# Layer 2 pipeline: laying of finished groups on the Pool engine, and the order of the closing matmuls and transposes in a Tensor engine step

A Trainium2 kernel in raw Bass, reviewed for correctness before it was run.

## The reference

~~~python
import numpy as np
import jax
import jax.numpy as jnp
def _softmax(x, axis=-1):
    return jax.nn.softmax(x, axis=axis)
def _gelu(x):
    return jax.nn.gelu(x, approximate=True)
def _silu(x):
    return jax.nn.silu(x)
def _sigmoid(x):
    return jax.nn.sigmoid(x)
def _layernorm(x, axis=-1, eps=1e-05):
    m = jnp.mean(x, axis=axis, keepdims=True)
    v = jnp.var(x, axis=axis, keepdims=True)
    return (x - m) / jnp.sqrt(v + eps)
def _scatter_add(tgt, idx, src, axis=0):
    return tgt.at[idx].add(src)
def _segment_sum(src, seg, n):
    return jax.ops.segment_sum(src, seg, n)
kernel_name = 'mk_conv_preact_d4_conv_nhwc128_r2_9e0c8b'
def setup_inputs(seed: int=0):
    np.random.seed(seed)
    _w = jnp.asarray
    def _rec_inputs():
        import jax
        import jax.numpy as jnp
        _gk = jax.random.key(seed)
        x = 7.22e-05 + 1 * jax.random.normal(jax.random.fold_in(_gk, 1), (1, 128, 128, 64), jnp.float32)
        return x
    x = _rec_inputs()
    def _L0_conv_setup():
        import jax, jax.numpy as jnp
        import numpy as np
        D_PAIR = 64
        N_HEAD = 4
        D_HID = 32
        SCALING = 1.0 / np.sqrt(D_HID)
        def _layernorm(x, gamma, beta, eps=1e-05):
            mu = jnp.mean(x, axis=-1, keepdims=True)
            var = jnp.var(x, axis=-1, keepdims=True)
            return (x - mu) * jax.lax.rsqrt(var + eps) * gamma + beta
        key = jax.random.key(seed)
        ks = jax.random.split(key, 12)
        B, L = (1, 128)
        s = 0.02
        return {'pair': jax.random.normal(ks[0], (B, L, L, D_PAIR), dtype=jnp.float32), 'gamma': jnp.ones((D_PAIR,), jnp.float32), 'beta': jnp.zeros((D_PAIR,), jnp.float32), 'Wq': jax.random.normal(ks[1], (D_PAIR, N_HEAD * D_HID), jnp.float32) * s, 'Wk': jax.random.normal(ks[2], (D_PAIR, N_HEAD * D_HID), jnp.float32) * s, 'Wv': jax.random.normal(ks[3], (D_PAIR, N_HEAD * D_HID), jnp.float32) * s, 'Wb': jax.random.normal(ks[4], (D_PAIR, N_HEAD), jnp.float32) * s, 'Wg': jax.random.normal(ks[5], (D_PAIR, N_HEAD * D_HID), jnp.float32) * s, 'bg': jnp.ones((N_HEAD * D_HID,), jnp.float32), 'Wo': jax.random.normal(ks[6], (N_HEAD * D_HID, D_PAIR), jnp.float32) * s, 'bo': jnp.zeros((D_PAIR,), jnp.float32)}
    _L0_conv_all = _L0_conv_setup()
    _L0_conv_in = {k: v for k, v in _L0_conv_all.items() if k in ('gamma', 'beta', 'Wq', 'Wk', 'Wv', 'Wb', 'Wg', 'bg', 'Wo', 'bo')}
    del _L0_conv_all
    def _L1_conv_setup():
        import jax, jax.numpy as jnp
        import numpy as np
        DIM = 64
        QK = 64
        HEADS = 8
        NWIN = 8
        KVWIN = 4
        TOPK = 4
        SCALE = QK ** (-0.5)
        key = jax.random.key(seed)
        ks = jax.random.split(key, 7)
        N, H, W = (4, 128, 128)
        x = jax.random.normal(ks[0], (N, H, W, DIM), jnp.float32)
        qkv_w = jax.random.normal(ks[1], (2 * QK + DIM, DIM), jnp.float32) * 0.02
        qkv_b = jnp.zeros((2 * QK + DIM,), jnp.float32)
        wo_w = jax.random.normal(ks[2], (DIM, DIM), jnp.float32) * 0.02
        wo_b = jnp.zeros((DIM,), jnp.float32)
        dw_w = jax.random.normal(ks[3], (3, 3, 1, DIM), jnp.float32) * 0.1
        dw_b = jnp.zeros((DIM,), jnp.float32)
        return {'x': x, 'qkv_w': qkv_w, 'qkv_b': qkv_b, 'wo_w': wo_w, 'wo_b': wo_b, 'dw_w': dw_w, 'dw_b': dw_b}
    _L1_conv_all = _L1_conv_setup()
    _L1_conv_in = {k: v for k, v in _L1_conv_all.items() if k in ('qkv_w', 'qkv_b', 'wo_w', 'wo_b', 'dw_w', 'dw_b')}
    del _L1_conv_all
    def _L2_conv_setup():
        import jax, jax.numpy as jnp
        import numpy as np
        T0, T1 = (0.0, 0.2)
        NUM_STEPS = 8
        def _build_A(pt, k):
            B, N, P, D = pt.shape
            x = pt - pt.mean(axis=-1, keepdims=True)
            x = x / (pt.std(axis=-1, ddof=1, keepdims=True) + 1e-06)
            corr = jnp.einsum('bnpd,bnqd->bnpq', x, x) / (D - 1 + 1e-06)
            kk = min(k + 1, P)
            _, idx = jax.lax.top_k(corr, kk)
            bi = jnp.arange(B)[:, None, None, None]
            ni = jnp.arange(N)[None, :, None, None]
            pi = jnp.arange(P)[None, None, :, None]
            mask = jnp.zeros_like(corr).at[bi, ni, pi, idx].set(1.0)
            A = corr * mask
            A = 0.5 * (A + jnp.swapaxes(A, -1, -2))
            A = A + jnp.eye(P, dtype=A.dtype)
            deg = jnp.clip(A.sum(-1), 1e-06, None)
            dinv = deg ** (-0.5)
            return dinv[..., :, None] * A * dinv[..., None, :]
        def _rhs(A, L, theta_w, alpha_raw, x):
            alpha = jnp.minimum(jax.nn.softplus(alpha_raw), 2.0)
            diff = alpha * jnp.einsum('bnpr,bnrd->bnpd', L, x)
            react = jnp.einsum('bnpr,bnrd->bnpd', A, x) @ theta_w.T
            return diff + react
        def _odeint(A, theta_w, alpha_raw, y0):
            P = A.shape[-1]
            L = jnp.eye(P, dtype=A.dtype) - A
            h = jnp.asarray((T1 - T0) / NUM_STEPS, y0.dtype)
            f = lambda y: _rhs(A, L, theta_w, alpha_raw, y)
            def step(y, _):
                k1 = f(y)
                k2 = f(y + 0.5 * h * k1)
                k3 = f(y + 0.5 * h * k2)
                k4 = f(y + h * k3)
                return (y + h / 6.0 * (k1 + 2 * k2 + 2 * k3 + k4), None)
            y, _ = jax.lax.scan(step, y0, None, length=NUM_STEPS)
            return y
        key = jax.random.key(seed)
        k1, k2 = jax.random.split(key, 2)
        B, N, P, D = (16, 128, 32, 64)
        patch_tokens = jax.random.normal(k1, (B, N, P, D), dtype=jnp.float32)
        theta_w = jax.random.normal(k2, (D, D), dtype=jnp.float32) * 0.05
        alpha_raw = jnp.full((1,), 0.1, dtype=jnp.float32)
        return {'patch_tokens': patch_tokens, 'theta_w': theta_w, 'alpha_raw': alpha_raw, 'k': 8}
    _L2_conv_all = _L2_conv_setup()
    _L2_conv_in = {k: v for k, v in _L2_conv_all.items() if k in ('theta_w', 'alpha_raw')}
    del _L2_conv_all
    def _L3_conv_setup():
        import jax, jax.numpy as jnp
        import numpy as np
        B, N, DIN, DOUT = (16, 64, 64, 64)
        key = jax.random.key(seed)
        k = jax.random.split(key, 4)
        scale_w = 1.0 / np.sqrt(DIN)
        return {'X': jax.random.normal(k[0], (B, N, N, DIN), dtype=jnp.float32), 'Ws': jax.random.normal(k[1], (15, DIN, DOUT), dtype=jnp.float32) * scale_w, 'Wm': jax.random.normal(k[2], (DOUT, DOUT), dtype=jnp.float32) * (1.0 / np.sqrt(DOUT)), 'bm': jax.random.normal(k[3], (DOUT,), dtype=jnp.float32) * 0.01}
    _L3_conv_all = _L3_conv_setup()
    _L3_conv_in = {k: v for k, v in _L3_conv_all.items() if k in ('Ws', 'Wm', 'bm')}
    del _L3_conv_all
    return {'x': x, 'L0_conv_gamma': _L0_conv_in['gamma'], 'L0_conv_beta': _L0_conv_in['beta'], 'L0_conv_Wq': _L0_conv_in['Wq'], 'L0_conv_Wk': _L0_conv_in['Wk'], 'L0_conv_Wv': _L0_conv_in['Wv'], 'L0_conv_Wb': _L0_conv_in['Wb'], 'L0_conv_Wg': _L0_conv_in['Wg'], 'L0_conv_bg': _L0_conv_in['bg'], 'L0_conv_Wo': _L0_conv_in['Wo'], 'L0_conv_bo': _L0_conv_in['bo'], 'L1_conv_qkv_w': _L1_conv_in['qkv_w'], 'L1_conv_qkv_b': _L1_conv_in['qkv_b'], 'L1_conv_wo_w': _L1_conv_in['wo_w'], 'L1_conv_wo_b': _L1_conv_in['wo_b'], 'L1_conv_dw_w': _L1_conv_in['dw_w'], 'L1_conv_dw_b': _L1_conv_in['dw_b'], 'L2_conv_theta_w': _L2_conv_in['theta_w'], 'L2_conv_alpha_raw': _L2_conv_in['alpha_raw'], 'L3_conv_Ws': _L3_conv_in['Ws'], 'L3_conv_Wm': _L3_conv_in['Wm'], 'L3_conv_bm': _L3_conv_in['bm']}
def reference(x, L0_conv_gamma, L0_conv_beta, L0_conv_Wq, L0_conv_Wk, L0_conv_Wv, L0_conv_Wb, L0_conv_Wg, L0_conv_bg, L0_conv_Wo, L0_conv_bo, L1_conv_qkv_w, L1_conv_qkv_b, L1_conv_wo_w, L1_conv_wo_b, L1_conv_dw_w, L1_conv_dw_b, L2_conv_theta_w, L2_conv_alpha_raw, L3_conv_Ws, L3_conv_Wm, L3_conv_bm):
    import jax
    import jax.numpy as jnp
    def _L0_conv_ref(pair, gamma, beta, Wq, Wk, Wv, Wb, Wg, bg, Wo, bo):
        import jax, jax.numpy as jnp
        import numpy as np
        D_PAIR = 64
        N_HEAD = 4
        D_HID = 32
        SCALING = 1.0 / np.sqrt(D_HID)
        def _layernorm(x, gamma, beta, eps=1e-05):
            mu = jnp.mean(x, axis=-1, keepdims=True)
            var = jnp.var(x, axis=-1, keepdims=True)
            return (x - mu) * jax.lax.rsqrt(var + eps) * gamma + beta
        B, L = pair.shape[:2]
        x = _layernorm(pair, gamma, beta)
        q = (x @ Wq).reshape(B, L, L, N_HEAD, D_HID) * SCALING
        k = (x @ Wk).reshape(B, L, L, N_HEAD, D_HID)
        v = (x @ Wv).reshape(B, L, L, N_HEAD, D_HID)
        bias = x @ Wb
        gate = jax.nn.sigmoid(x @ Wg + bg)
        attn = jnp.einsum('bijhd,bikhd->bijkh', q, k)
        attn = attn + bias[:, None]
        attn = jax.nn.softmax(attn, axis=-2)
        out = jnp.einsum('bijkh,bikhd->bijhd', attn, v).reshape(B, L, L, N_HEAD * D_HID)
        out = gate * out
        return out @ Wo + bo
    def _L1_conv_ref(x, qkv_w, qkv_b, wo_w, wo_b, dw_w, dw_b):
        import jax, jax.numpy as jnp
        import numpy as np
        DIM = 64
        QK = 64
        HEADS = 8
        NWIN = 8
        KVWIN = 4
        TOPK = 4
        SCALE = QK ** (-0.5)
        N, H, W, C = x.shape
        J = NWIN
        h = H // J
        ckv = QK + DIM
        xr = x.reshape(N, J, h, W, C)
        qkv = jnp.einsum('njhwc,oc->njhwo', xr, qkv_w) + qkv_b
        q = qkv[..., :QK]
        kv = qkv[..., QK:]
        q_win = jax.lax.stop_gradient(q.mean((2, 3)))
        logits = jnp.einsum('nic,njc->nij', q_win * SCALE, q_win)
        _, topk_idx = jax.lax.top_k(logits, TOPK)
        kvp = kv.reshape(N, J, KVWIN, h // KVWIN, KVWIN, W // KVWIN, ckv).mean((3, 5))
        kvp = kvp.reshape(N, J, KVWIN * KVWIN, ckv)
        fkv = kvp[jnp.arange(N)[:, None, None], topk_idx]
        kf = fkv[..., :QK]
        vf = fkv[..., QK:]
        dh = QK // HEADS
        dv = DIM // HEADS
        kw2 = TOPK * KVWIN * KVWIN
        kf = kf.reshape(N, J, kw2, HEADS, dh)
        vf = vf.reshape(N, J, kw2, HEADS, dv)
        qp = q.reshape(N, J, h * W, HEADS, dh)
        attn = jnp.einsum('npqmd,npkmd->npmqk', qp * SCALE, kf)
        out = jnp.einsum('npmqk,npkmd->npqmd', attn, vf)
        out = out.reshape(N, H, W, DIM)
        v_glob = kv[..., QK:].reshape(N, H, W, DIM)
        g = jax.lax.conv_general_dilated(v_glob, dw_w, window_strides=(1, 1), padding='SAME', feature_group_count=DIM, dimension_numbers=('NHWC', 'HWIO', 'NHWC')) + dw_b
        out = out + g
        out = jnp.einsum('nhwc,oc->nhwo', out, wo_w) + wo_b
        return out
    def _L2_conv_ref(patch_tokens, theta_w, alpha_raw, k):
        import jax, jax.numpy as jnp
        import numpy as np
        T0, T1 = (0.0, 0.2)
        NUM_STEPS = 8
        def _build_A(pt, k):
            B, N, P, D = pt.shape
            x = pt - pt.mean(axis=-1, keepdims=True)
            x = x / (pt.std(axis=-1, ddof=1, keepdims=True) + 1e-06)
            corr = jnp.einsum('bnpd,bnqd->bnpq', x, x) / (D - 1 + 1e-06)
            kk = min(k + 1, P)
            _, idx = jax.lax.top_k(corr, kk)
            bi = jnp.arange(B)[:, None, None, None]
            ni = jnp.arange(N)[None, :, None, None]
            pi = jnp.arange(P)[None, None, :, None]
            mask = jnp.zeros_like(corr).at[bi, ni, pi, idx].set(1.0)
            A = corr * mask
            A = 0.5 * (A + jnp.swapaxes(A, -1, -2))
            A = A + jnp.eye(P, dtype=A.dtype)
            deg = jnp.clip(A.sum(-1), 1e-06, None)
            dinv = deg ** (-0.5)
            return dinv[..., :, None] * A * dinv[..., None, :]
        def _rhs(A, L, theta_w, alpha_raw, x):
            alpha = jnp.minimum(jax.nn.softplus(alpha_raw), 2.0)
            diff = alpha * jnp.einsum('bnpr,bnrd->bnpd', L, x)
            react = jnp.einsum('bnpr,bnrd->bnpd', A, x) @ theta_w.T
            return diff + react
        def _odeint(A, theta_w, alpha_raw, y0):
            P = A.shape[-1]
            L = jnp.eye(P, dtype=A.dtype) - A
            h = jnp.asarray((T1 - T0) / NUM_STEPS, y0.dtype)
            f = lambda y: _rhs(A, L, theta_w, alpha_raw, y)
            def step(y, _):
                k1 = f(y)
                k2 = f(y + 0.5 * h * k1)
                k3 = f(y + 0.5 * h * k2)
                k4 = f(y + h * k3)
                return (y + h / 6.0 * (k1 + 2 * k2 + 2 * k3 + k4), None)
            y, _ = jax.lax.scan(step, y0, None, length=NUM_STEPS)
            return y
        A = _build_A(jax.lax.stop_gradient(patch_tokens), k)
        alpha_scalar = alpha_raw.reshape(())
        y = _odeint(A, theta_w, alpha_scalar, patch_tokens)
        return jax.nn.relu(y)
    def _L3_conv_ref(X, Ws, Wm, bm):
        import jax, jax.numpy as jnp
        import numpy as np
        B, N, DIN, DOUT = (16, 64, 64, 64)
        Bb, Nn = (X.shape[0], X.shape[1])
        L = lambda v, i: v @ Ws[i - 1]
        diag_part = jnp.diagonal(X, axis1=1, axis2=2).transpose(0, 2, 1)
        sum_of_rows = X.mean(axis=2)
        sum_of_cols = X.mean(axis=1)
        sum_diag_part = diag_part.mean(axis=1)
        sum_all = sum_of_rows.mean(axis=1)
        ret = L(X, 10) + L(X.transpose(0, 2, 1, 3), 11)
        ret = ret + (L(sum_of_rows, 6) + L(sum_of_cols, 8) + L(diag_part, 12))[:, :, None, :]
        ret = ret + (L(sum_of_rows, 7) + L(sum_of_cols, 9) + L(diag_part, 13))[:, None, :, :]
        ret = ret + 2.0 * L(sum_diag_part, 14)[:, None, None, :]
        diag_term = L(diag_part, 1) + L(sum_of_rows, 3) + L(sum_of_cols, 4) + (L(sum_diag_part, 2) + L(sum_all, 5))[:, None, :]
        eye = jnp.eye(Nn, dtype=X.dtype)
        ret = ret + diag_term[:, :, None, :] * eye[None, :, :, None]
        return jax.nn.relu(ret @ Wm + bm)
    def _gn(v, G=32, eps=1e-05):
        B_, H_, W_, C_ = v.shape
        g = v.reshape(B_, H_, W_, G, C_ // G)
        m = jnp.mean(g, axis=(1, 2, 4), keepdims=True)
        s = jnp.var(g, axis=(1, 2, 4), keepdims=True)
        return ((g - m) / jnp.sqrt(s + eps)).reshape(v.shape)
    def _ln_c(v, eps=1e-06):
        m = jnp.mean(v, axis=-1, keepdims=True)
        s = jnp.var(v, axis=-1, keepdims=True)
        return (v - m) / jnp.sqrt(s + eps)
    def _ln_t(v, eps=1e-05):
        m = jnp.mean(v, axis=-1, keepdims=True)
        s = jnp.var(v, axis=-1, keepdims=True)
        return (v - m) / jnp.sqrt(s + eps)
    def _to_tokens(v):
        B_, H_, W_, C_ = v.shape
        return v.reshape(B_, H_ * W_, C_)
    def _from_tokens(t, like):
        return t.reshape(like.shape)
    x = x + _L0_conv_ref(_gn(x), L0_conv_gamma, L0_conv_beta, L0_conv_Wq, L0_conv_Wk, L0_conv_Wv, L0_conv_Wb, L0_conv_Wg, L0_conv_bg, L0_conv_Wo, L0_conv_bo)
    x = x + _L1_conv_ref(_gn(x), L1_conv_qkv_w, L1_conv_qkv_b, L1_conv_wo_w, L1_conv_wo_b, L1_conv_dw_w, L1_conv_dw_b)
    x = x + _L2_conv_ref(_gn(x), L2_conv_theta_w, L2_conv_alpha_raw, 8)
    x = x + _L3_conv_ref(_gn(x), L3_conv_Ws, L3_conv_Wm, L3_conv_bm)
    return x
_drawn_inputs = setup_inputs
def setup_inputs(seed=0):
    import zlib
    import numpy as np
    out = dict(_drawn_inputs(seed))
    spreads = {'L0_conv_gamma': (1.0, 0.6),
     'L0_conv_beta': (0.0, 0.8),
     'L0_conv_bg': (1.0, 0.6),
     'L0_conv_bo': (0.0, 0.1),
     'L1_conv_qkv_b': (0.0, 0.8),
     'L1_conv_wo_b': (0.0, 0.8),
     'L1_conv_dw_b': (0.0, 2.0)}
    factors = {'L0_conv_Wq': 8.0,
     'L0_conv_Wk': 8.0,
     'L0_conv_Wv': 8.0,
     'L0_conv_Wb': 8.0,
     'L0_conv_Wg': 8.0,
     'L0_conv_Wo': 8.0,
     'L1_conv_qkv_w': 6.351,
     'L1_conv_wo_w': 3.646,
     'L1_conv_dw_w': 7.419,
     'L3_conv_bm': 64.0,
     'L2_conv_theta_w': 8.0}
    for name, (base, spread) in spreads.items():
        noise = np.random.default_rng([zlib.crc32(name.encode()), seed]).standard_normal(out[name].shape)
        drawn = base * np.exp(spread * noise) if base else spread * noise
        out[name] = jnp.asarray(drawn.astype(out[name].dtype))
    for name, factor in factors.items():
        out[name] = (out[name] * factor).astype(out[name].dtype)
    return out
~~~

## The kernel before

This version passed the check below.

Parts that the change does not touch are left out, as marked.

~~~python
from contextlib import ExitStack
from math import comb
import concourse.bass as bass
import numpy as np
from concourse import mybir
F32 = mybir.dt.float32
BF16 = mybir.dt.bfloat16
ALU = mybir.AluOpType
ACT = mybir.ActivationFunctionType
AX = mybir.AxisListType
ds = bass.ds
L = 128
C = 64
HEADS, HD = 4, 32
ROWS = 4
GROUPS = L // ROWS
CH = ROWS * L
NWIN, KVW = 8, 4
TOPW = 4
TAPS = 9
QHEADS, QD = 8, 8
CELL = (L // NWIN // KVW) * (L // KVW)
TOPK = 8
STEPS, T_END = 8, 0.2
DEG = 4 * STEPS
H_STEP = T_END / STEPS
BABY = 4
GIANTS = DEG // BABY
BIG = 3.0e38
PW = L + 2
CONSTS = {}
# ... lines 32 to 35 left out
NCONST = _at
# ... lines 37 to 62 left out
class Memory:
    ARENA_COLS = 7000
    def __init__(self, nc, ctx):
        self.nc, self.ctx, self.sems, self.chains = nc, ctx, {}, {}
        def sb(name, shape):
            return ctx.enter_context(nc.sbuf_tensor(name, shape, F32))
# ... lines 69 to 89 left out
        self.parts = [ctx.enter_context(nc.sbuf_tensor(f"parts{b}", [3, 512], BF16)) for b in range(2)]
        self.part_sum = ctx.enter_context(nc.sbuf_tensor("part_sum", [3, 128], BF16))
        self.rounded = ctx.enter_context(nc.sbuf_tensor("rounded", [128, C], BF16))
# ... lines 93 to 95 left out
        self.bank = [ctx.enter_context(nc.psum_tensor(f"bank{i}", [128, 512], F32)) for i in range(2)]
        self.duo = ctx.enter_context(nc.psum_tensor("duo", [128, 2, 512], F32))
        self.bank += [self.duo[:, i, :] for i in range(2)]
        self.quad = ctx.enter_context(nc.psum_tensor("quad", [128, 4, 512], F32))
# ... lines 100 to 102 left out
    def sem(self, name):
        if name not in self.sems:
            self.sems[name] = self.ctx.enter_context(self.nc.semaphore(name))
# ... lines 106 to 130 left out
def load_and_prepare(nc, m, args):
    S = m.sem
# ... lines 133 to 152 left out
    PIECES = 4
    per = L // PIECES
    BANKS = L // 8
# ... lines 156 to 172 left out
    DOUBLINGS = [1, 2, 4, 8]
    m.power_turn = turn
    TURNED_FIRST = 4
    TURNED_BY = [4, 6, 8, 10]
    MEASURED_BY = [4, 4, 5, 7]
# ... lines 178 to 329 left out
def group_norm(nc, m, layer, loads=(), loaded=None, pool_aside=None, dve_aside=None):
# ... lines 331 to 335 left out
    S = lambda name: m.sem("gn_" + name)
# ... lines 337 to 369 left out
def layer0_norm(nc, m):
# ... lines 371 to 377 left out
    S = lambda name: m.sem(f"z_{name}")
# ... lines 379 to 384 left out
    BANKS = L // 8
    LAG = 2
    LOADS1 = 10
    BATCH_ENDS = (6, 11, BANKS)
    POOL_SCALES = (*range(8), 12, 14)
    VECTOR_SCALES = (8, 9, 10, 11, 13, 15)
    THIRD = 8
# ... lines 392 to 552 left out
def layer0_attention(nc, m):
    ident = m.k("ident", 128)
    m.arena_at = HEADS * L
    HALF = ROWS // 2
    PAIR = 2 * L
    WIDE = ROWS * HEADS * L
# ... lines 559 to 567 left out
    S = lambda name: m.sem(f"l0_{name}")
# ... lines 569 to 575 left out
    out_made, x1_ready, swapped = S("out_made"), S("x1_ready"), S("swapped")
    STEPS0 = GROUPS + 2
    low, high, turn_a, turn_b = m.quad[:, 0, :], m.quad[:, 1, :], m.bank[0], m.bank[1]
    total_bank, av_bank = m.bank[2], m.bank[3]
    def at(r, h, w=L):
        return slice((r * HEADS + h) * w, (r * HEADS + h + 1) * w)
    def row(r):
        return slice(r * L, (r + 1) * L)
    def of_head(t, h):
        return t.rearrange("p (r h x) -> p h r x", r=ROWS, h=HEADS)[:, h, :, :]
    def head(h):
        return slice(h * HD, (h + 1) * HD)
    def both(of_low, of_high, cols):
        return ((of_low[:, cols], slice(0, C)), (of_high[:, cols], slice(C, 128)))
    def by_half(t):
        return t.rearrange("p (h x) -> p h x", h=2)
    with nc.Block() as block:
        @block.gpsimd
        def _(pool):
            step = m.chain(pool, "pool")
            for g in range(STEPS0):
# ... lines 597 to 603 left out
                for h in range(HEADS):
                    if g < GROUPS:
                        pool.wait_ge(shifted, HEADS * g + h + 1)
                        scored = of_head(prob[b], h)
                        pool.tensor_tensor(scored, scored, of_head(least[b], h).broadcast_to([128, ROWS, L]),
                                           ALU.subtract).then_inc(lowered, 1)
                if g >= 2:
                    pool.wait_ge(rwide_ready, g - 1)
                    if g < GROUPS:
                        pool.wait_ge(lowered, HEADS * (g + 1))
                    pool.wait_ge(x1_ready, g - 1)
                    for e in range(2):
                        there, here = slice(e * C, (e + 1) * C), slice((1 - e) * C, (2 - e) * C)
                        step(pool.tensor_copy(m.pairs(HALF * (g - 2), HALF, m.x1s)[there], m.pairs(HALF * (g - 2), HALF)[here]))
        @block.scalar
        def _(act):
# ... lines 620 to 634 left out
            keep_qk(0)
            for g in range(GROUPS + 1):
                own, past = g < GROUPS, g >= 1
                if past:
                    for r in range(ROWS):
                        keep_turn(g - 1, r)
                if own:
                    exponentials(g, g % 2, 0)
                if g + 1 < GROUPS:
                    keep_qk(g + 1)
                if own:
# ... lines 646 to 656 left out
        def _(dve):
# ... lines 658 to 665 left out
            for g in range(STEPS0):
                b = g % 2
                own, past, older = g < GROUPS, 1 <= g <= GROUPS, g >= 2
                if older:
                    dve.wait_ge(sums_turned, g - 1)
# ... lines 671 to 696 left out
                if older:
                    dve.wait_ge(out_made, g - 1)
                    inner = m.pairs(HALF * (g - 2), HALF)
                    dve.scalar_tensor_tensor(out=inner, in0=total_bank[:, 0:PAIR].rearrange("p (i c) -> p i c", i=2),
                                             scalar=m.bo[:, :], in1=inner, op0=ALU.add, op1=ALU.add).then_inc(x1_ready, 1)
# ... lines 702 to 721 left out
        def _(pe):
            def project_qk(g):
                cols = slice(2 * g * L, (2 * g + 2) * L)
                for w, into in ((0, slice(0, 256)), (1, slice(256, 512))):
                    for bank, part in both(low, high, into):
                        last = pe.matmul(bank, m.w0[part, w * 128:(w + 1) * 128], m.z[part, cols], start=True, stop=True)
                last.then_inc(qk_made, 1)
            def project_gv(g):
                cols = slice(2 * g * L, (2 * g + 2) * L)
                for bank, part in both(turn_a, turn_b, slice(0, 256)):
                    pe.matmul(bank, m.w0[part, 384:512], m.z[part, cols], start=True, stop=True)
                for i in range(2):
                    for bank, part in both(turn_a, turn_b, slice(256 + i * L, 256 + (i + 1) * L)):
                        last = pe.matmul(bank, m.z[part, (2 * g + i) * L:(2 * g + i + 1) * L], m.w0[part, 256:384],
                                         start=True, stop=True)
# ... lines 737 to 765 left out
            for g in range(STEPS0):
                b = g % 2
                own, past, older = g < GROUPS, 1 <= g <= GROUPS, g >= 2
                if own:
                    pe.wait_ge(q_ready, g + 1)
# ... lines 771 to 788 left out
                if past:
                    pe.wait_ge(kept, 4 * (g - 1) + 2)
                    turn(g - 1, 3)
                if g + 1 < GROUPS:
                    pe.wait_ge(shifted, HEADS * g + 2)
                    project_qk(g + 1)
# ... lines 795 to 815 left out
def layer1_tiles(m):
    at = [L * L // 2 + L * L // 4 + GROUPS * KVW]
    def take(cols, rows=128):
        first = at[0]
# ... lines 820 to 845 left out
def layer1(nc, m):
    ident = m.k("ident", 128)
    ident64 = ident[0:C, 0:C]
    TOKENS = NWIN * KVW * KVW
# ... lines 850 to 879 left out
    BANKS = L // 8
    SPANS = BANKS // 2
    PAIRS = L // 2
    S = lambda name: m.sem(f"l1_{name}")
    B = m.bank
    by_window = lambda t: t.rearrange("p (w c) -> p w c", w=NWIN)
    by_tap = lambda t: t.rearrange("p (y x o) -> p y x o", y=3, x=3)
    lower, upper = slice(0, C), slice(C, 128)
    def out_rows(g):
        return m.flat[:, g * CH:(g + 1) * CH]
# ... lines 890 to 1089 left out
def layer2(nc, m, args):
    ident = m.k("ident", 128)
    ident64 = ident[0:C, 0:C]
    KINDS = 15
    HALF = ROWS // 2
    PAIR = 2 * L
# ... lines 1096 to 1100 left out
    m.k3_w = m.take(KINDS * C, C)
    m.colsum = m.take(PAIR)
    nat_tiles = iter(m.nat[:, n:n + CH] for n in range(0, L * C, CH))
    flat_tiles = iter(m.flat[:, n:n + CH] for n in range(L * L // 2, L * L, CH))
    xs, xsT = (t[:, 0:PAIR] for t in (next(nat_tiles), next(nat_tiles)))
    yT = [t[:, k:k + PAIR] for t in (next(nat_tiles), next(nat_tiles)) for k in (0, PAIR)]
    yn = [t[:, k:k + PAIR] for t in (next(nat_tiles),) for k in (0, PAIR)]
    cor, rem, a1, h2, a2, h4, v12T, v12n, v34T = (next(nat_tiles) for _ in range(9))
    a4, a8 = ([next(flat_tiles) for _ in range(2)] for _ in range(2))
    zs = [[t[:, k:k + PAIR].rearrange("p (n x) -> p n x", n=HALF) for t in (next(flat_tiles),) for k in (0, PAIR)] for _ in range(2)]
    held = next(flat_tiles)[:, 0:PAIR]
    weighed = [t[:, k:k + L] for t in (next(flat_tiles),) for k in (0, L)]
    st = m.take(6 * ROWS)
    mv = m.take(2 * ROWS).rearrange("p (r s) -> p r s", s=2)
    std, rstd, deg, dsq, square_inv = (m.take(ROWS) for _ in range(5))
    dinv = [m.take(ROWS) for _ in range(4)]
    top = m.take(8 * ROWS)
    S = lambda name: m.sem(f"l2_{name}")
    y_ready, y_turned, yn_ready, stats_ready, measured, std_ready, std_eased, rstd_ready, xs_ready, xs_turned, xsT_ready = map(
        S, "y_ready y_turned yn_ready stats_ready measured std_ready std_eased rstd_ready xs_ready xs_turned xsT_ready".split())
    cor_made, cor_ready, topk_step, rem_ready, diag_added, m_turned, deg_summed, deg_ready, dsq_ready, square_inv_ready, yn_weighed = map(
        S, "cor_made cor_ready topk_step rem_ready diag_added m_turned deg_summed deg_ready dsq_ready square_inv_ready yn_weighed".split())
    a1_ready, a2_made, h2_ready, a2_ready, a4_made, h4_ready, a4_ready, a8_made, a8_ready = map(
        S, "a1_ready a2_made h2_ready a2_ready a4_made h4_ready a4_ready a8_made a8_ready".split())
    v12_made, v12_ready, v12_turned, v12n_ready, v34_made, v34_ready, laid, ws_turned, ws_kept, w_made, w_kept = map(
        S, "v12_made v12_ready v12_turned v12n_ready v34_made v34_ready laid ws_turned ws_kept w_made w_kept".split())
    high_made, horner_made, z_ready = ([S(f"{name}_{half}") for half in ("first", "last")] for name in ("high_made", "horner_made", "z_ready"))
    summed, weighed_ready, final_made, held_ready, x3_ready = map(S, "summed weighed_ready final_made held_ready x3_ready".split())
    B = m.bank
    group_norm(nc, m, 2, [
        (m.k3_ws.rearrange("d (k e) -> d k e", k=KINDS), args["L3_conv_Ws"].rearrange("k d e -> d k e")),
        (m.k3_wm, args["L3_conv_Wm"]),
        (m.k3_bm, args["L3_conv_bm"].rearrange("(a c) -> a c", a=1)),
    ], m.sem("l3_loaded"))
    def quarters(t):
        return t.rearrange("p (n x) -> p n x", n=ROWS)
    def col(n, w=L):
        return slice(n * w, (n + 1) * w)
    def x_of(g):
        return m.flat[:, PAIR * g:PAIR * (g + 1)]
    def stage(s):
        inside = lambda g: g if 0 <= g < GROUPS else None
        return inside(s), inside(s - 1), inside(s - 2), inside(s + 1)
    with nc.Block() as block:
        @block.gpsimd
        def _(pool):
            step = m.chain(pool, "pool")
            step(pool.memset(m.colsum, 0.0))
            for s in range(-1, GROUPS + 2):
                p, c, r, a = stage(s)
                if c is not None:
                    pool.wait_ge(h4_ready, c + 1)
                    if c >= 2:
                        pool.wait_ge(summed, 2 * (c - 1))
                    pool.tensor_tensor(quarters(a4[c % 2]), quarters(h4), square_inv.unsqueeze(2).broadcast_to([128, ROWS, L]),
                                       ALU.mult).then_inc(a4_ready, 1)
                if p is not None:
                    if s >= 3:
                        pool.wait_ge(laid, s - 2)
                    pool.wait_ge(rem_ready, p + 1)
                    pool.tensor_tensor(quarters(rem), quarters(rem), ident.unsqueeze(1).broadcast_to([128, ROWS, 128]),
                                       ALU.add).then_inc(diag_added, 1)
                    pool.wait_ge(dsq_ready, p + 1)
                    fresh = quarters(yn[p % 2])
                    pool.tensor_tensor(fresh, fresh, dsq.unsqueeze(2).broadcast_to([128, ROWS, C]), ALU.mult).then_inc(yn_weighed, 1)
                if r is not None:
                    if p is not None:
                        pool.wait_ge(yn_weighed, p + 1)
                    if r > 0:
                        pool.wait_ge(laid, r)
                    pool.wait_ge(x3_ready, r + 1)
                    for e in range(2):
                        half = slice(e * C, (e + 1) * C)
                        source = x_of(r)[half, :].rearrange("p (t j) -> p t j", t=HALF)
                        step(pool.tensor_copy(m.rows3[:, ROWS * r + e:ROWS * (r + 1):2, :], source))
                        step(pool.tensor_copy(m.cols3[:, :, ROWS * r + e:ROWS * (r + 1):2].rearrange("p j t -> p t j"), source))
                    pool.tensor_tensor(m.colsum, m.colsum, x_of(r), ALU.add).then_inc(laid, 1)
        @block.scalar
        def _(act):
            def keep_z(g, half, k):
                if k == 0:
                    act.wait_ge(high_made[half], g + 1)
                else:
                    act.wait_ge(horner_made[half], 3 * g + k)
                place = 2 * (3 - k)
                kept = zs[half][k % 2]
                if k == 3:
                    act.activation(kept[:, :, 0:C], m.quad[:, HALF * half:HALF * (half + 1), C:2 * C], ACT.Copy).then_inc(z_ready[half], 1)
                else:
                    act.activation(kept, m.quad[:, HALF * half:HALF * (half + 1), place * C:(place + 2) * C],
                                   ACT.Copy).then_inc(z_ready[half], 1)
            for s in range(-1, GROUPS + 2):
                p, c, r, a = stage(s)
                if a is not None:
                    if a >= 4:
                        act.wait_ge(held_ready, a - 3)
                    act.activation(yT[a % 4], x_of(a), ACT.Identity, scale=m.scale2[:, :], bias=m.shift2[:, :]).then_inc(y_ready, 1)
                if s == -1:
                    for half in range(2):
                        act.wait_ge(ws_turned, half + 1)
                        cols = slice(512 * half, min(512 * (half + 1), KINDS * C))
                        act.activation(m.k3_wsT[:, cols], m.quad[0:C, half, 0:cols.stop - cols.start], ACT.Copy).then_inc(ws_kept, 1)
                if s == 0:
                    for half in range(2):
                        act.wait_ge(w_made, half + 1)
                        cols = slice(512 * half, min(512 * (half + 1), KINDS * C))
                        act.activation(m.k3_w[:, cols], m.quad[0:C, 2 + half, 0:cols.stop - cols.start], ACT.Copy).then_inc(w_kept, 1)
                if r is not None:
                    keep_z(r, 0, 3)
                    keep_z(r, 1, 0)
                if p is not None:
                    act.wait_ge(xs_turned, p + 1)
                    act.activation(xsT, B[2][:, 0:PAIR], ACT.Copy).then_inc(xsT_ready, 1)
                if c is not None:
                    act.wait_ge(a2_made, c + 1)
                    if c > 0:
                        act.wait_ge(a4_made, c)
                    act.activation(h2, B[0][:, :], ACT.Copy, scale=0.5).then_inc(h2_ready, 1)
                if r is not None:
                    keep_z(r, 1, 1)
                if c is not None:
                    act.wait_ge(v12_made, c + 1)
                    act.activation(v12T, B[1][:, :], ACT.Copy).then_inc(v12_ready, 1)
                if p is not None:
                    act.wait_ge(cor_made, p + 1)
                    if p > 0:
                        act.wait_ge(a2_made, p)
                    act.activation(cor.rearrange("p (t e x) -> p e t x", t=HALF, e=2),
                                   m.duo[:, :, 0:PAIR].rearrange("p e (t x) -> p e t x", t=HALF),
                                   ACT.Copy, scale=1.0 / (C - 1 + 1e-6)).then_inc(cor_ready, 1)
                if r is not None:
                    keep_z(r, 1, 2)
# ... lines 1233 to 1247 left out
                if c is not None:
                    act.wait_ge(v34_made, c + 1)
                    act.activation(v34T, B[1][:, :], ACT.Copy).then_inc(v34_ready, 1)
                if a is not None:
                    act.wait_ge(measured, a + 1)
                    act.activation(std, mv[:, :, 1], ACT.Sqrt, scale=C / (C - 1)).then_inc(std_ready, 1)
                if p is not None:
                    act.wait_ge(deg_ready, p + 1)
                    if p > 0:
                        act.wait_ge(yn_weighed, p)
                        act.wait_ge(square_inv_ready, 2 * p)
                    act.activation(dsq, deg, ACT.Sqrt).then_inc(dsq_ready, 1)
# ... lines 1260 to 1264 left out
        def _(dve):
            def weigh(g, half):
                dve.wait_ge(summed, 2 * g + half + 1)
                if g > 0:
                    dve.wait_ge(final_made, g)
                dve.tensor_tensor(weighed[half].rearrange("p (n x) -> p n x", n=HALF), m.quad[:, HALF * half:HALF * (half + 1), 0:C],
                                  dinv[g % 4][:, HALF * half:HALF * (half + 1)].unsqueeze(2).broadcast_to([128, HALF, C]),
                                  ALU.mult).then_inc(weighed_ready, 1)
            def finish(g):
                dve.wait_ge(final_made, g + 1)
                dve.scalar_tensor_tensor(out=held, in0=yT[g % 4], scalar=m.c0[:, :], in1=B[3][:, 0:PAIR],
                                         op0=ALU.mult, op1=ALU.add).then_inc(held_ready, 1)
                dve.wait_ge(held_ready, g + 1)
                dve.scalar_tensor_tensor(out=x_of(g), in0=held, scalar=0.0, in1=x_of(g),
                                         op0=ALU.max, op1=ALU.add).then_inc(x3_ready, 1)
            def by_degree(t):
                return t.unsqueeze(2).broadcast_to([128, ROWS, L])
            for s in range(-1, GROUPS + 2):
                p, c, r, a = stage(s)
                if c is not None:
                    dve.wait_ge(h2_ready, c + 1)
                    if c > 0:
                        dve.wait_ge(v34_made, c)
                    dve.tensor_tensor(quarters(a2), quarters(h2), by_degree(square_inv), ALU.mult).then_inc(a2_ready, 1)
                if r is not None:
                    weigh(r, 0)
                if p is not None:
                    before = p * (4 * ROWS + 1)
                    dve.wait_ge(cor_ready, p + 1)
                    for n in range(ROWS):
                        dve.max(top[:, 8 * n:8 * n + 8], cor[:, col(n)]).then_inc(topk_step, 1)
                    if p > 0:
                        dve.wait_ge(m_turned, p)
                    for n in range(ROWS):
                        dve.wait_ge(topk_step, before + n + 1)
                        dve.match_replace(rem[:, col(n)], top[:, 8 * n:8 * n + 8], cor[:, col(n)], -BIG).then_inc(topk_step, 1)
                    for n in range(ROWS):
                        dve.wait_ge(topk_step, before + ROWS + n + 1)
                        dve.max(top[:, 8 * n:8 * n + 8], rem[:, col(n)]).then_inc(topk_step, 1)
                    dve.wait_ge(topk_step, before + 3 * ROWS)
                    dve.memset(top.rearrange("p (n k) -> p n k", k=8)[:, :, 1:8], -BIG).then_inc(topk_step, 1)
                    dve.wait_ge(topk_step, before + 3 * ROWS + 1)
                    for n in range(ROWS):
                        dve.match_replace(rem[:, col(n)], top[:, 8 * n:8 * n + 8], rem[:, col(n)], -BIG).then_inc(topk_step, 1)
                    dve.wait_ge(topk_step, before + 4 * ROWS + 1)
                    dve.scalar_tensor_tensor(out=rem, in0=rem, scalar=-BIG, in1=cor, op0=ALU.is_equal, op1=ALU.mult).then_inc(rem_ready, 1)
                if r is not None:
                    weigh(r, 1)
                if a is not None:
                    dve.wait_ge(yn_ready, a + 1)
                    for n in range(ROWS):
                        last = dve.bn_stats(st[:, 6 * n:6 * n + 6], yn[a % 2][:, col(n, C)])
                    last.then_inc(stats_ready, 1)
                    dve.wait_ge(stats_ready, a + 1)
# ... lines 1319 to 1328 left out
                if p is not None:
                    dve.wait_ge(m_turned, p + 1)
                    for n in range(ROWS):
                        last = dve.tensor_tensor_reduce(cor[:, col(n)], rem[:, col(n)], B[2][:, col(n)], 1.0, 0.0,
                                                        ALU.add, ALU.add, deg[:, n:n + 1])
                    last.then_inc(deg_summed, 1)
# ... lines 1335 to 1343 left out
                    for n in range(ROWS):
                        last = dve.tensor_scalar(a1[:, col(n)], cor[:, col(n)], square_inv[:, n:n + 1], 0.5, ALU.mult, ALU.mult)
                    last.then_inc(a1_ready, 1)
                if a is not None:
# ... lines 1348 to 1354 left out
                if a is not None:
# ... lines 1356 to 1358 left out
                    for n in range(ROWS):
                        last = dve.tensor_scalar(xs[:, col(n, C)], yn[a % 2][:, col(n, C)], mv[:, n, 0:1], rstd[:, n:n + 1],
                                                 ALU.subtract, ALU.mult)
                    last.then_inc(xs_ready, 1)
                if r is not None:
                    finish(r)
                    dve.wait_ge(x3_ready, r + 1)
                    dve.bn_stats(m.stats[:, 6 * r:6 * r + 6], x_of(r))
                    dve.tensor_reduce(m.rowsum[:, HALF * r:HALF * (r + 1)], x_of(r).rearrange("p (t j) -> p t j", t=HALF), AX.X, ALU.add)
        @block.tensor
        def _(pe):
            def square(scaled, plain):
                for n in range(ROWS):
                    last = pe.matmul(B[0][:, col(n)], scaled[:, col(n)], plain[:, col(n)], start=True, stop=True)
                return last
            def theta(n, vT, part):
                return pe.matmul(m.quad[:, n, :], vT[:, col(n)], m.theta[:, part, :], start=(part == 0), stop=False, skip_group_check=True)
            def horner(g, half, k):
                pe.wait_ge(z_ready[half], 4 * g + k + 1)
                place = 2 * (2 - k)
                for n in range(HALF):
                    row = HALF * half + n
                    last = pe.matmul(m.quad[:, row, place * C:(place + 2) * C], a8[g % 2][:, col(row)], zs[half][k % 2][:, n, :],
                                     start=False, stop=(k == 2), skip_group_check=True)
                last.then_inc(horner_made[half], 1)
            def sum_up(g, half):
                pe.wait_ge(z_ready[half], 4 * g + 4)
                for n in range(HALF):
                    row = HALF * half + n
                    last = pe.matmul(m.quad[:, row, 0:C], a4[g % 2][:, col(row)], zs[half][1][:, n, 0:C],
                                     start=False, stop=True, skip_group_check=True)
                last.then_inc(summed, 1)
            def kind_weights():
                pe.wait_ge(m.sem("l3_loaded"), 16 * 3)
                for half, ks in enumerate((range(0, 8), range(8, KINDS))):
                    for k in ks:
                        last = pe.transpose(m.quad[0:C, half, col(k - 8 * half, C)], m.k3_ws[:, col(k, C)], ident64)
                    last.then_inc(ws_turned, 1)
                for half, ks in enumerate((range(0, 8), range(8, KINDS))):
                    pe.wait_ge(ws_kept, half + 1)
                    for k in ks:
                        last = pe.matmul(m.quad[0:C, 2 + half, col(k - 8 * half, C)], m.k3_wsT[:, col(k, C)], m.k3_wm,
                                         start=True, stop=True)
                    last.then_inc(w_made, 1)
            for s in range(-1, GROUPS + 2):
# ... lines 1404 to 1406 left out
                if p is not None:
                    pe.wait_ge(xs_ready, p + 1)
                    for t in range(HALF):
                        last = pe.transpose(B[2][:, col(t)], xs[:, col(t)], ident)
                    last.then_inc(xs_turned, 1)
                if c is not None:
# ... lines 1413 to 1416 left out
                if r is not None:
                    horner(r, 1, 0)
                    sum_up(r, 0)
                if p is not None:
                    pe.wait_ge(xsT_ready, p + 1)
                    if r is not None and r > 0:
                        pe.wait_ge(held_ready, r)
                    for t in range(HALF):
                        for e in range(2):
                            half = xsT[e * C:(e + 1) * C, col(t)]
                            last = pe.matmul(B[2 + e][:, col(t)], half, half, start=True, stop=True)
                    last.then_inc(cor_made, 1)
                if c is not None:
                    pe.wait_ge(yn_weighed, c + 1)
                    pe.wait_ge(a2_ready, c + 1)
                    if c > 0:
                        pe.wait_ge(v34_ready, c)
                    for n in range(ROWS):
                        for e, power in enumerate((a1, a2)):
                            last = pe.matmul(B[1][e * C:(e + 1) * C, col(n)], yn[c % 2][:, col(n, C)], power[:, col(n)],
                                             start=True, stop=True, skip_group_check=True)
                    last.then_inc(v12_made, 1)
                if r is not None:
                    horner(r, 1, 1)
                if c is not None:
                    square(a2, h2).then_inc(a4_made, 1)
                    pe.wait_ge(v12_ready, c + 1)
                    for n in range(ROWS):
                        last = pe.transpose(B[1][:, col(n)], v12T[:, col(n)], ident)
                    last.then_inc(v12_turned, 1)
                if r is not None:
                    horner(r, 1, 2)
                if a is not None:
                    pe.wait_ge(y_ready, a + 1)
                    if p is not None:
                        pe.wait_ge(cor_ready, p + 1)
                    for t in range(HALF):
                        last = pe.transpose(B[2][:, col(t)], yT[a % 4][:, col(t)], ident)
                    last.then_inc(y_turned, 1)
                if c is not None:
                    if c > 0:
                        pe.wait_ge(weighed_ready, 2 * c - 1)
                    else:
                        pe.wait_ge(w_kept, 2)
                    theta(0, v12T, 0)
                    theta(1, v12T, 0)
                if r is not None:
                    sum_up(r, 1)
                if c is not None:
                    pe.wait_ge(v12n_ready, c + 1)
                    for n in range(ROWS):
                        last = pe.matmul(B[1][:, col(n)], v12n[:, col(n)], a2[:, col(n)], start=True, stop=True)
                    last.then_inc(v34_made, 1)
                    pe.wait_ge(a4_ready, c + 1)
                    square(a4[c % 2], h4).then_inc(a8_made, 1)
                    if c > 0:
                        pe.wait_ge(weighed_ready, 2 * c)
                    theta(2, v12T, 0)
                    theta(3, v12T, 0)
                if r is not None:
                    pe.wait_ge(weighed_ready, 2 * r + 2)
                    if p is not None:
                        pe.wait_ge(cor_ready, p + 1)
                    for half in range(2):
                        last = pe.transpose(B[3][:, col(half)], weighed[half], ident)
                    last.then_inc(final_made, 1)
                if p is not None:
                    pe.wait_ge(diag_added, p + 1)
                    if a is not None:
                        pe.wait_ge(yn_ready, a + 1)
                    for n in range(ROWS):
                        last = pe.transpose(B[2][:, col(n)], rem[:, col(n)], ident)
                    last.then_inc(m_turned, 1)
                if c is not None:
                    pe.wait_ge(v34_ready, c + 1)
                    theta(0, v34T, 1)
                    theta(1, v34T, 1).then_inc(high_made[0], 1)
                    theta(2, v34T, 1)
                    pe.wait_ge(a8_ready, c + 1)
                    horner(c, 0, 0)
                if c is not None:
                    horner(c, 0, 1)
                    theta(3, v34T, 1).then_inc(high_made[1], 1)
                    horner(c, 0, 2)
def layer3(nc, m, args, out):
    ident = m.k("ident", 128)
    ident64 = ident[0:C, 0:C]
    COLS = 8
    STEPS3 = L // COLS
    w, wm, bm = m.k3_w, m.k3_wm, m.k3_bm
    spread_scale = m.take(C, C)
    both = m.take(2 * C)
    rows_raw, rows_x, cols_raw, cols_x, diag_raw, diag_x = (m.take(L, C) for _ in range(6))
    col_half = m.take(L)
    mean_diag, mean_all, mean_diag2 = (m.take(1, C) for _ in range(3))
    of_row, of_col = m.take(C), m.take(C)
    diag_term, own_place = m.take(C), m.take(4 * COLS)
    split = m.take(3 * C)
    rest = m.take(C)
    before, ready = ([m.nat[:, (2 * n + b) * CH:(2 * n + b + 1) * CH] for b in range(2)] for n in range(2))
    diag_tile = [m.nat[:, (4 + n) * CH:(5 + n) * CH] for n in range(4)]
    s_flat = m.flat[0:3, L * L // 2:L * L // 2 + L * C]
    S = lambda name: m.sem(f"l3_{name}")
    B = m.bank
    kind = lambda k: w[:, (k - 1) * C:k * C]
    by_col = lambda t: t.rearrange("p (j x) -> p j x", j=COLS)
    def sums_of_cols(pool):
        step = m.chain(pool, "pool")
        step(pool.memset(both[C:128, C:2 * C], 0.0))
        step(pool.tensor_copy(both[0:C, C:2 * C], ident64))
        step(pool.tensor_tensor(col_half, m.colsum[:, 0:L], m.colsum[:, L:2 * L], ALU.add))
        step(pool.tensor_copy(cols_raw, col_half[C:128, :]))
        step(pool.tensor_tensor(cols_raw, cols_raw, col_half[0:C, :], ALU.add))
        step(pool.tensor_scalar(cols_raw, cols_raw, 1.0 / L, None, ALU.mult))
    def raw_rows(dve):
        for e in range(2):
            dve.tensor_scalar(rows_raw[:, e:L:2], m.rowsum[e * C:(e + 1) * C, :], 1.0 / L, None, ALU.mult)
        dve.tensor_copy(diag_raw, m.img[0:C, 0:L * L:L + 1])
        dve.tensor_reduce(own_place, ident.rearrange("p (k x) -> p x k", x=4 * COLS), AX.X, ALU.add)
    group_norm(nc, m, 3, pool_aside=sums_of_cols, dve_aside=raw_rows)
    prepared, terms_made, split_ready = S("prepared"), S("terms_made"), S("split_ready")
    parts_ready, ret_made, added, out_ready = (S(n) for n in ("parts_ready", "ret_made", "added", "out_ready"))
    sent = [S("sent_even"), S("sent_odd")]
    def result(b):
        return m.quad[:, 2 * b:2 * b + 2, :].rearrange("p k (j x) -> p (k j) x", j=COLS // 2)
    def lay_diag(eng, n):
        place = own_place[:, n * COLS:(n + 1) * COLS].unsqueeze(2).broadcast_to([128, COLS, C])
        return eng.tensor_tensor(by_col(diag_tile[n]), diag_term.unsqueeze(1).broadcast_to([128, COLS, C]), place, ALU.mult)
    with nc.Block() as block:
# ... lines 1546 to 1556 left out
        def _(dve):
# ... lines 1558 to 1587 left out
            for t in range(STEPS3):
# ... lines 1589 to 1593 left out
                if 1 <= t <= 3:
                    dve.wait_ge(S("diag_laid"), t)
                own = slice(32 * (t // 4), 32 * (t // 4 + 1))
                dve.tensor_tensor(before[b][own, :], before[b][own, :], diag_tile[t % 4][own, :], ALU.add).then_inc(added, 1)
                dve.wait_ge(added, 2 * t + 2)
# ... lines 1599 to 1603 left out
        def _(pe):
# ... lines 1605 to 1612 left out
            def add_of_col(t):
                pe.wait_ge(parts_ready, t + 1)
                for k in range(2):
                    some = slice(k * COLS // 2, (k + 1) * COLS // 2)
                    last = pe.matmul(result(t % 2)[:, some, 0:C], m.part_sum[:, :], m.parts[t % 2][:, some.start * C:some.stop * C],
                                     start=False, stop=True, skip_group_check=True)
# ... lines 1619 to 1661 left out
_INS = ['x', 'L0_conv_gamma', 'L0_conv_beta', 'L0_conv_Wq', 'L0_conv_Wk', 'L0_conv_Wv', 'L0_conv_Wb', 'L0_conv_Wg',
        'L0_conv_bg', 'L0_conv_Wo', 'L0_conv_bo', 'L1_conv_qkv_w', 'L1_conv_qkv_b', 'L1_conv_wo_w', 'L1_conv_wo_b',
        'L1_conv_dw_w', 'L1_conv_dw_b', 'L2_conv_theta_w', 'L2_conv_alpha_raw', 'L3_conv_Ws', 'L3_conv_Wm', 'L3_conv_bm']
def kernel(**inputs):
# ... lines 1666 to 1669 left out
    for name in _INS:
        a = np.ascontiguousarray(inputs[name])
        arrays[f"in_{name}"] = a
        args[name] = nc.dram_tensor(f"in_{name}", a.shape, mybir.dt.from_np(a.dtype), kind="ExternalInput").ap()
    arrays["in_constants"] = constants()
    args["constants"] = nc.dram_tensor("in_constants", (128, NCONST), F32, kind="ExternalInput").ap()
    out = nc.dram_tensor("out", (1, L, L, C), F32, kind="ExternalOutput").ap()
# ... lines 1677 to 1680 left out
~~~

## The change

The Pool engine now copies a finished group into the row and column images at the start of the following step, once the Vector engine has completed that step's `a2`. The copies then fill the time before `h4` arrives instead of sitting at the tail of a step. On the Tensor engine the final transposes of group r move behind the theta and first Horner matmuls of group c. They fill the wait for the Scalar engine's next `keep_z`, and `rem` is turned sooner.

~~~diff
--- before.py
+++ after.py
@@ -1145,10 +1145,24 @@
         @block.gpsimd
         def _(pool):
             step = m.chain(pool, "pool")
             step(pool.memset(m.colsum, 0.0))
-            for s in range(-1, GROUPS + 2):
+            def lay(g):
+                if g > 0:
+                    pool.wait_ge(laid, g)
+                pool.wait_ge(x3_ready, g + 1)
+                for e in range(2):
+                    half = slice(e * C, (e + 1) * C)
+                    source = x_of(g)[half, :].rearrange("p (t j) -> p t j", t=HALF)
+                    step(pool.tensor_copy(m.rows3[:, ROWS * g + e:ROWS * (g + 1):2, :], source))
+                    step(pool.tensor_copy(m.cols3[:, :, ROWS * g + e:ROWS * (g + 1):2].rearrange("p j t -> p t j"), source))
+                pool.tensor_tensor(m.colsum, m.colsum, x_of(g), ALU.add).then_inc(laid, 1)
+            for s in range(-1, GROUPS + 3):
                 p, c, r, a = stage(s)
+                if 0 <= s - 3 < GROUPS:
+                    if c is not None:
+                        pool.wait_ge(a2_ready, c + 1)
+                    lay(s - 3)
                 if c is not None:
                     pool.wait_ge(h4_ready, c + 1)
                     if c >= 2:
                         pool.wait_ge(summed, 2 * (c - 1))
@@ -1162,20 +1176,8 @@
                                        ALU.add).then_inc(diag_added, 1)
                     pool.wait_ge(dsq_ready, p + 1)
                     fresh = quarters(yn[p % 2])
                     pool.tensor_tensor(fresh, fresh, dsq.unsqueeze(2).broadcast_to([128, ROWS, C]), ALU.mult).then_inc(yn_weighed, 1)
-                if r is not None:
-                    if p is not None:
-                        pool.wait_ge(yn_weighed, p + 1)
-                    if r > 0:
-                        pool.wait_ge(laid, r)
-                    pool.wait_ge(x3_ready, r + 1)
-                    for e in range(2):
-                        half = slice(e * C, (e + 1) * C)
-                        source = x_of(r)[half, :].rearrange("p (t j) -> p t j", t=HALF)
-                        step(pool.tensor_copy(m.rows3[:, ROWS * r + e:ROWS * (r + 1):2, :], source))
-                        step(pool.tensor_copy(m.cols3[:, :, ROWS * r + e:ROWS * (r + 1):2].rearrange("p j t -> p t j"), source))
-                    pool.tensor_tensor(m.colsum, m.colsum, x_of(r), ALU.add).then_inc(laid, 1)
         @block.scalar
         def _(act):
             def keep_z(g, half, k):
                 if k == 0:
@@ -1472,15 +1474,8 @@
                     if c > 0:
                         pe.wait_ge(weighed_ready, 2 * c)
                     theta(2, v12T, 0)
                     theta(3, v12T, 0)
-                if r is not None:
-                    pe.wait_ge(weighed_ready, 2 * r + 2)
-                    if p is not None:
-                        pe.wait_ge(cor_ready, p + 1)
-                    for half in range(2):
-                        last = pe.transpose(B[3][:, col(half)], weighed[half], ident)
-                    last.then_inc(final_made, 1)
                 if p is not None:
                     pe.wait_ge(diag_added, p + 1)
                     if a is not None:
                         pe.wait_ge(yn_ready, a + 1)
@@ -1493,11 +1488,18 @@
                     theta(1, v34T, 1).then_inc(high_made[0], 1)
                     theta(2, v34T, 1)
                     pe.wait_ge(a8_ready, c + 1)
                     horner(c, 0, 0)
+                    theta(3, v34T, 1).then_inc(high_made[1], 1)
+                    horner(c, 0, 1)
+                if r is not None:
+                    pe.wait_ge(weighed_ready, 2 * r + 2)
+                    if p is not None:
+                        pe.wait_ge(cor_ready, p + 1)
+                    for half in range(2):
+                        last = pe.transpose(B[3][:, col(half)], weighed[half], ident)
+                    last.then_inc(final_made, 1)
                 if c is not None:
-                    horner(c, 0, 1)
-                    theta(3, v34T, 1).then_inc(high_made[1], 1)
                     horner(c, 0, 2)
 def layer3(nc, m, args, out):
     ident = m.k("ident", 128)
     ident64 = ident[0:C, 0:C]
~~~

## The check

The check is the build for the chip, then a run in the instruction-level simulator with its race detector on. The run must end, and the outputs must be finite and agree with the reference within bounds. The ways it can end:

A. it passes
B. a data race: two accesses to the same memory (SBUF, PSUM or DRAM) that nothing orders, a PSUM bank conflict among them
C. a semaphore race: a wait that different increments can meet, or an increment or clear that is not ordered with a wait and can change what the wait sees
D. deadlock or hang: instructions wait on each other for ever, whether the build finds the cycle, the simulator stops, or the run times out
E. NaN or inf turns up in an output or on the way
F. wrong values: finite, but they differ from the reference by more than the check allows
G. a read of memory that was never written or still holds another tile's data, or an access out of bounds
H. the build refuses the kernel: no space, an operand or instruction that the hardware rules do not allow, or a check of the builder such as low-precision accumulation
I. the chip stops the program with an error

## The review, before the run

With step s, the groups are p=s, c=s-1, r=s-2, a=s+1, and `GROUPS` is 32.

**Deadlock, Pool side.** At step s Pool first waits `a2_ready` for c+1, then `x3_ready` for s-2.
- `x3_ready` s-2 comes from `finish(s-3)`, which ends DVE step s-1.
- `a2_ready` c+1 is DVE's first act of step s. It needs `h2_ready`, which needs `a2_made`. Behind those stand `xs_ready` and `a1_ready` from DVE step s-1, and `v34_made` c from the previous PE step.
- None of these needs a Pool act of step s. `yn_weighed` c+1 was raised in Pool step s-1.

**Deadlock, Tensor side.** This place deserves the least trust. `final_made` r+1 now comes after `horner(c, 0, 1)`, which needs `z_ready[0]` 4c+2, so `keep_z(c, 0, 1)` must run without needing `finish(r)`.
- Step s+1 on ACT opens with a wait on `held_ready` a-3, which is r+1, so a `keep_z(c, 0, 1)` placed there would close a cycle.
- The next visible ACT act after that `yT` write is `keep_z(r, 0, 3)`. The k=0..2 copies of half 0 must therefore stand in the omitted lines that end the previous ACT step, after `v34T` and `dsq`.
- `dsq` needs `deg_ready`, which DVE raises before `finish(r)`. `m_turned`, which it needs, precedes the moved block on PE.
- `keep_z(c, 0, 2)` needs only `horner(c, 0, 1)`. No cycle.

**Counts of `laid`.** `lay(g)` raises it to g+1. At step s the call `lay(s-3)` makes it s-2, exactly what `pool.wait_ge(laid, s - 2)` asks. The first case is s=3, count 1; the last with p is s=31, count 29. Pool's loop runs to s=34, so `lay(31)` runs. There c is None and `x3_ready` 32 comes from DVE step 33. All 32 groups are laid once.

**B[3].** Cor matmuls write it, ACT copies it out, final transposes rewrite it, and `finish` reads it.
- The final block keeps `pe.wait_ge(cor_ready, p + 1)`.
- The next cor waits `held_ready` r of its own step, which covers the group just finished.
- With p None, `weighed_ready` 2r+2 follows DVE's own wait on `held_ready` of r-1.

**B[2] without the earlier cor wait.** The final block used to wait `cor_ready` before `rem` was turned into B[2]. At s=31 a is None, so neither the y transpose nor `yn_ready` supplies an order. The chain `diag_added` ← `rem_ready` ← DVE's `cor_ready` p+1 still does.

**Quad banks.** `theta(3, v34T, 1)` writes row 3 while ACT may read rows 0 and 1: different banks. Rows 2 and 3 were opened by part 0 after `weighed_ready` 2c. Horner on row 3 starts only next step, so accumulation order and `high_made[1]` counts are unchanged.

**`weighed`.** `weigh(g, half)` waits `final_made` g before rewriting it. Safe.

**`yT`.** Four slots; `finish(r)` releases slot r%4 before ACT writes a=r+4. Safe.

**a4 and `square_inv`.** `a4` now follows the copies but still precedes `diag_added`. DVE's new degree values come after `m_turned`, so Pool's read stays ahead of that update. Its `summed` wait is untouched.

**Removed `yn_weighed` wait.** The copies touch `x_of`, `rows3`, `cols3` and `colsum`, none of which is `yn`. No other engine is shown waiting on `laid`. `x_of(g)` is written only by `finish(g)`, and it lies in the lower half of `flat`, away from the tiles in the upper half.

**Pool against Pool.** Each copy goes through `step`, and the `colsum` addition is guarded by `laid` g on the next call. Safe.

**Semaphores.** `a2_ready`, `laid`, `final_made` and `high_made` each keep one raising engine and rising thresholds.

**Numerics, shapes, uninitialised reads.** The operands are the same and each row's accumulation order is the same.

What remains is the omitted lines, where a wait could assume the earlier `final_made`.

A 93%, B 2.5%, C 0.5%, D 2.5%, E 0.2%, F 0.8%, G 0.2%, H 0.2%, I 0.1%

Forecast: A.

## The result

The version failed with a data race.

~~~text
RaceCondition: Serialization hazard (Pool instruction with Q7 core 4 writing SBUF partitions 64-79 then Pool instruction with Q7 core 0 writing SBUF partitions 64-79): the earlier instruction is Pool instruction #273 and engine Pool is only synchronized with Pool instructions through #272 when the current instruction issues; two Q7 cores both reading, or both writing, the same 16 SBUF partitions at the same time can corrupt data and hang the Pool engine (seen on trn2 hardware). Make the Pool engine wait for the earlier instruction's completion before it issues the current one.
Earlier instruction:
I-7191 :  PL TensorTensor wait:S[l2_dsq_ready]>=3 out=[dt.float32@nat_set+2048:[[8192, 128], [1, 256]]] in=[dt.float32@nat_set+2048:[[8192, 128], [1, 256]], dt.float32@arena_set+3308:[[7000, 128], [1, 4], [0, 64]]] op=AluOpType.mult  update:S[l2_yn_weighed]++1
Current instruction:
I-7194 :  PL TensorCopy wait:S[l2_x3_ready]>=1 out=[dt.float32@img_set+1064960:[[16640, 64], [256, 2], [1, 128]]] in=[dt.float32@flat_set:[[16384, 64], [1, 256]]]  update:S[pool_chain]++1
~~~

## The repair

A later version passed the same check. Against the failing version:

~~~diff
--- before.py
+++ after.py
@@ -1153,30 +1153,30 @@
                 for e in range(2):
                     half = slice(e * C, (e + 1) * C)
                     source = x_of(g)[half, :].rearrange("p (t j) -> p t j", t=HALF)
                     step(pool.tensor_copy(m.rows3[:, ROWS * g + e:ROWS * (g + 1):2, :], source))
                     step(pool.tensor_copy(m.cols3[:, :, ROWS * g + e:ROWS * (g + 1):2].rearrange("p j t -> p t j"), source))
                 pool.tensor_tensor(m.colsum, m.colsum, x_of(g), ALU.add).then_inc(laid, 1)
             for s in range(-1, GROUPS + 3):
                 p, c, r, a = stage(s)
                 if 0 <= s - 3 < GROUPS:
+                    pool.wait_ge(yn_weighed, min(s, GROUPS))
                     if c is not None:
                         pool.wait_ge(a2_ready, c + 1)
                     lay(s - 3)
+                    pool.wait_ge(laid, s - 2)
                 if c is not None:
                     pool.wait_ge(h4_ready, c + 1)
                     if c >= 2:
                         pool.wait_ge(summed, 2 * (c - 1))
                     pool.tensor_tensor(quarters(a4[c % 2]), quarters(h4), square_inv.unsqueeze(2).broadcast_to([128, ROWS, L]),
                                        ALU.mult).then_inc(a4_ready, 1)
                 if p is not None:
-                    if s >= 3:
-                        pool.wait_ge(laid, s - 2)
                     pool.wait_ge(rem_ready, p + 1)
                     pool.tensor_tensor(quarters(rem), quarters(rem), ident.unsqueeze(1).broadcast_to([128, ROWS, 128]),
                                        ALU.add).then_inc(diag_added, 1)
                     pool.wait_ge(dsq_ready, p + 1)
                     fresh = quarters(yn[p % 2])
                     pool.tensor_tensor(fresh, fresh, dsq.unsqueeze(2).broadcast_to([128, ROWS, C]), ALU.mult).then_inc(yn_weighed, 1)
         @block.scalar
         def _(act):
             def keep_z(g, half, k):
~~~

## Which parts matter

Each of these was run through the same check:

- only the part of the repair at lines 1162 to 1162 (from `if c is not None:`) of the failing version: passed the check
- only the part of the repair at lines 1165 to 1165 (from `if c is not None:`) of the failing version: failed with a data race, as before
- only the part of the repair at lines 1172 to 1173 (from `if s >= 3:`) of the failing version: failed with a data race, as before

## Why

**The lines.** In step s the failing version ends its Pool work with the weighing of `yn[p % 2]`, which raises `yn_weighed`. Step s+1 then opens with `pool.wait_ge(a2_ready, c + 1)` and `lay(s - 3)`. The old code had `pool.wait_ge(yn_weighed, p + 1)` directly before the copies. The change deleted that wait when it moved them.

**Why the copies cross cores.** For each `e`, `source = x_of(g)[half, :]` is one 64-partition half, and both halves go into the same `m.rows3[:, ...]`. One of them must change partitions. The message shows which: the input starts at `flat_set` partition 0, and the output starts at `img_set+1064960`. With 16640 elements to a row that is partition 64. So Q7 core 0 writes partitions 64-79, which core 4 writes in the full 128-partition weighing.

**The trip.** `S[l2_dsq_ready]>=3` means p=2, so the earlier instruction is the weighing of s=2, which raises `yn_weighed` to 3. `S[l2_x3_ready]>=1` means g=0, so the current one is the first copy of `lay(0)` at s=3.

**Why nothing orders them.**
- `x3_ready` 1 comes from `finish(0)` in DVE step 2, behind `final_made` 1 of PE step 2. There c=1, so PE's shown wait is `pe.wait_ge(yn_weighed, c + 1)`, which is 2. That is one short of 3.
- `a2_ready` 3 waits `h2_ready` 3, behind `a2_made` 3, and `v34_made` 2. The latter is of PE step 2. PE's shown wait for `yn_weighed` 3 stands in step 3, before the v12 matmuls. The PE lines that lead to `a2_made` are left out, but the message confirms that they do not cover the weighing.

In code order the Pool engine instruction just before the weighing is the `rem` addition that raises `diag_added`. This fits "only synchronized with Pool instructions through #272": `m_turned` carries that addition on to DVE.

The general count is the same. From s=3 to s=32 the copies of step s need `yn_weighed` s, and `x3_ready` s-2 supplies s-1.

**The repair.** The line `pool.wait_ge(yn_weighed, min(s, GROUPS))` removes the fault. At s=3 it asks for 3, and at s=31 for 31. From s=32 on it stays at 32, the last value that the weighing reaches. It makes Pool wait for the completion of the earlier instruction, so it cures the hazard and does not hide it. It cannot block for ever on its own account, since the weighing was issued one Pool step before, or earlier. This part alone passed.

The other two parts move the `laid` wait from before the `rem` addition to just after `lay(s - 3)`. Each alone failed with a data race as before, and neither is needed to pass. The Tensor engine reordering stays unchanged in the passing version and has no part in the failure.

**Not settled.** The definitions of `m.rows3` and `m.chain` are left out. No run shows how often the two instructions would overlap in time. Both `laid` parts together without the `yn_weighed` wait were not run.

## On a chip

Possibly: the tool message says that two Q7 cores writing the same 16 partitions at once can corrupt data and hang the Pool engine, as seen on trn2 hardware. The Trainium skill's GPSIMD Engine Reference adds that a core may start the next Pool instruction while other cores are still finishing the one before; what it reports as measured is stale reads, whereas here the two writes go to different tensors, so the harm itself rests on the message. How often the two would overlap on a chip is not shown.

## The review in hindsight

The review looked straight at the deleted line and cleared it: "Removed `yn_weighed` wait. The copies touch `x_of`, `rows3`, `cols3` and `colsum`, none of which is `yn`." It assumed that a wait between two Pool instructions matters only when they share bytes. On this engine the eight cores are not ordered against each other, so shared partitions count too.

The paragraph "Pool against Pool" then checked only the copies and the `colsum` addition against one another. It did not ask which Pool instruction stands directly before `lay(s - 3)`.

The code gave enough to suspect it. Two 64-partition halves of `x_of(g)` are copied into one `m.rows3[:, ...]`, so one copy must cross partitions. The old `yn_weighed` wait stood right before those copies and served no byte of `yn`, which was a sign that it ordered cores. Counting the remaining waits at s=3 gives `yn_weighed` 2 through `x3_ready`, where 3 is needed, and no shown line makes `a2_ready` supply it.

The deadlock paragraph had noted that "`yn_weighed` c+1 was raised in Pool step s-1". That was enough for the deadlock question, but it is the order of issue and proves no completion. The findings on the Tensor engine order and on the `laid` counts are consistent with the passing version.

## What to carry to other kernels

When a Pool instruction reads from one set of partitions and writes another, find the Pool instructions issued just before and just after it and look in each case for a wait on the earlier one's completion, even if the two share no bytes. When a same-engine wait on Pool is deleted or the work behind it is moved, count what the remaining waits prove at the first trip; a chain through other engines may be one group short. Program order on Pool does not order its cores.
